# A change to a kernel

A Trainium2 kernel in raw Bass. Each change is traced through the code before it is run; then its result is given, and at the end why.

## The inputs

From the reference program:

~~~python
kernel_name = 'mk_seq_postln_d1_jaxref_r4_80aa3b'
~~~

The reference program's inputs, by name, type and shape:

~~~text
L0_attn_x: float32 [8, 512, 256]
L0_attn_ln1_w: float32 [256]
L0_attn_ln1_b: float32 [256]
L0_attn_Wqk: float32 [64, 256]
L0_attn_bqk: float32 [64]
L0_attn_Wv: float32 [512, 256]
L0_attn_bv: float32 [512]
L0_attn_Wg: float32 [512, 256]
L0_attn_bg: float32 [512]
L0_attn_Wo: float32 [256, 512]
L0_attn_bo: float32 [256]
L0_attn_ln2_w: float32 [256]
L0_attn_ln2_b: float32 [256]
L0_attn_gamma: float32 [4, 64]
L0_attn_beta: float32 [4, 64]
L0_attn_pos_emb: float32 [65]
L0_ffn_Wfc_s: float32 [256, 1024]
L0_ffn_bfc_s: float32 [1024]
L0_ffn_Wproj_s: float32 [1024, 256]
L0_ffn_bproj_s: float32 [256]
L0_ffn_Wr: float32 [256, 8]
L0_ffn_Wfc: float32 [8, 256, 1024]
L0_ffn_bfc: float32 [8, 1024]
L0_ffn_Wproj: float32 [8, 1024, 256]
L0_ffn_bproj: float32 [8, 256]
~~~

## The kernel

This version passes the check below. Parts that the changes do not touch are left out, as marked.

~~~python
from contextlib import ExitStack
import numpy as np
import concourse.bass as bass
from concourse import mybir
F32 = mybir.dt.float32
F32R = mybir.dt.float32r
BF16 = mybir.dt.bfloat16
I32 = mybir.dt.int32
U32 = mybir.dt.uint32
ALU = mybir.AluOpType
ACT = mybir.ActivationFunctionType
AX = mybir.AxisListType.X
P = 128
B, T, D = 8, 512, 256
N = B * T
QK = 64
E = 512
# ... lines 18 to 20 left out
NE = 8
KD = D // P
KE = E // P
KH = HID // P
TT = T // P
NT = N // P
S = 512
ST = S // P
# ... lines 29 to 35 stand in the diff
assert SMALL >= NE
# ... lines 37 to 42 stand in the diff
BR = LO + 1
RSQRT_SEED = float(0x5F3759DF)
BQK, GQ, GK, BQ, BK, L1W, L1B, BG = 0, 2, 4, 6, 8, 10, 12, 14
NVEC = 18
def is_int(n):
    return isinstance(n, int)
def size(r, small):
    return HT if (r >= BIG if is_int(r) else small) else ST
def tiles(r, small):
    if r >= BIG if is_int(r) else small:
        return BIG * (ST - HT) + r * HT
    return r * ST
def need(engine, sem, n):
    if not is_int(n) or n > 0:
        engine.wait_ge(sem, n)
class Links:
    def __init__(self, engine, sem):
        self.engine, self.sem, self.base, self.k, self.loop = engine, sem, 0, 0, None
# ... lines 61 to 66 left out
    def at(self, base):
# ... lines 68 to 84 left out
def moments(nc, link, st, mean, var, tmp):
    part = lambda i: st[:, :, i]
# ... lines 87 to 93 left out
def build(nc, a, out):
    ctx = ExitStack()
# ... lines 96 to 103 stand in the diff
        ident = keep("ident", [P, P], F32)
        ones2 = keep("ones2", [P, P], F32R)
# ... lines 106 to 117 left out
        bank = [ctx.enter_context(nc.psum_tensor(f"bank{i}", [P, 512], F32)) for i in range(8)]
        attention(nc, a, locals())
        experts(nc, a, out, locals())
def attention(nc, a, shared):
    ident, ones2, logits = (shared[k] for k in ("ident", "ones2", "logits"))
    wstage, wfc1, wpj1, bpj_raw, bpj = (shared[k] for k in ("wstage", "wfc1", "wpj1", "bpj_raw", "bpj"))
# ... lines 124 to 130 stand in the diff
        pair = lambda n, s: [sb(n + p, s, F32R) for p in "hl"]
        vec = sb("vec", [P, NVEC])
        rope = sb("rope", [P, 2, T])
        offs = sb("offs", [P, 2, T])
        bias = sb("bias", [P, G])
        ln2 = sb("ln2", [P, 2, D])
        wr = sb("wr", [P, KD, NE])
        wqk, wv, wg, wo = (pair(n, s) for n, s in (("wqk", [P, 2, KD, P]), ("wv", [P, KD, E]),
                                                   ("wg", [P, KD, E]), ("wo", [P, KE, D])))
        wrh, wrl = pair("wr", [P, KD, NE])
# ... lines 141 to 147 stand in the diff
        xT = sb("xT", [P, KD, T])
        v = sb("v", [P, TT, E])
# ... lines 150 to 174 left out
        raw_bv, raw_bo = raw[0:BR, 3584:3584 + E], shared["bpj_raw"][1 - SHW]
        ld_v0, ld_c0, ld_c1, ld_c = sem("norm_consts_loaded"), sem("bias_rows_loaded"), sem("rope_loaded"), sem("consts_loaded")
# ... lines 177 to 183 stand in the diff
        v_mm, v_ev, q_mm, q_ev, qkr_rd, heads_rd = (sem(n) for n in ("v_product", "v_ready", "qk_product", "qk_ready", "qk_roped", "heads_ready"))
        o_mm, o_ev, g_mm, g_ev = (sem(n) for n in ("o_product", "o_evacuated", "gate_product", "gate_ready"))
# ... lines 186 to 191 left out
        x1h_rd, x1l_rd, sh_st, x1_st = (sem(n) for n in ("x1h_ready", "x1l_ready", "parts_stored", "x1_stored"))
# ... lines 193 to 204 stand in the diff
        def steps(engine, step, last_in_loop=B - 1, end=B + 2):
# ... lines 206 to 215 left out
        def _(sp):
            sp.dma_start(x_in[:, :, :], bidx(x_view, 0)).then_inc(ld_x, 16)
            def load(done, *pairs):
                for dst, src in pairs:
                    sp.dma_start(dst, src).then_inc(done, 16)
# ... lines 221 to 224 left out
            load(ld_c1, (rope[:, :, :], a["rope"]))
            load(ld_w[2], (raw_g, a["wg"]))
# ... lines 227 to 233 stand in the diff
                sp.dma_start(bias[h * G:(h + 1) * G, :], skew).then_inc(ld_c, 16)
            def first_parts(n):
                done, dst = (((g_mm, 4 * B), (xTh[:, :, :], xTl[:, :, :])), ((o_mm, 2 * B), (uh[:, 0:KD, :], uh[:, KD:, :])))[n]
                sp.wait_ge(*done)
                sp.wait_ge(sh_st, 32 * (B - 2))
                for q in range(2):
                    sp.dma_start(dst[q].bitcast(F32), XHL[n].rearrange("p (q k n) -> q p k n", q=2, k=KD)[q]).then_inc(ld_xT[n], 16)
            def step(b):
                main, ahead, o, last = stages(b)
# ... lines 243 to 248 left out
                if last:
                    sp.wait_ge(x1_rd, c + 1)
                    sp.dma_start(bidx(x1_view, c), x1[:, :, :]).then_inc(x1_st, 16)
                    sp.dma_start(bidx(res_view, c), x1[:, :, :]).then_inc(x1_st, 16)
# ... lines 253 to 259 left out
                if last:
                    dst = XHL[bass.ds(c, 1)].rearrange("b p n -> (b p) n")
                    sp.wait_ge(x1h_rd, 2 * c + 2)
                    sp.dma_start(dst[:, 0:KD * T], x1h[:, :, :].bitcast(F32).rearrange("p k n -> p (k n)")).then_inc(sh_st, 16)
                    sp.wait_ge(x1l_rd, 2 * c + 2)
                    sp.dma_start(dst[:, KD * T:], x1l[:, :, :].bitcast(F32).rearrange("p k n -> p (k n)")).then_inc(sh_st, 16)
# ... lines 266 to 282 stand in the diff
                nc.gpsimd.memset(tile[:, :].bitcast(F32), 0.0).then_inc(zeroed, 1)
# ... lines 284 to 286 left out
            for c in range(2):
                w = (wfc1, wpj1)[c]
                src = wstage[:, c, :].rearrange("p (k n) -> p k n", k=w[0].shape[1])
                nc.gpsimd.tensor_scalar(w[0][:, :, :], src, 1.0, 0.0, ALU.mult, ALU.add).then_inc(split_s, 1)
                pool.wait_ge(split_s, 2 * c + 1)
                nc.gpsimd.tensor_tensor(w[1][:, :, :], src, w[0][:, :, :].bitcast(F32), ALU.subtract).then_inc(split_s, 1)
            pool.wait_ge(split_s, 4)
        @block.scalar
        def _(act):
# ... lines 296 to 307 left out
            def normed(o, i, k, done):
                for t in range(TT):
                    last = nc.scalar.activation(o[:, t, :], i[:, t, :], ACT.Identity, scale=rs[:, k + t:k + t + 1],
                                                bias=shift[:, k + t:k + t + 1])
                last.then_inc(done, 1)
# ... lines 313 to 319 left out
            def beside(*chunks):
                for j in chunks:
                    expert_chunk(j)
            def step(b):
                main, ahead, o, last = stages(b)
                at = lambda n: is_int(b) and b == n
# ... lines 326 to 404 left out
        def _(dve):
            link = Links(dve, dve_own)
            tt = nc.vector.tensor_tensor
            stt = nc.vector.scalar_tensor_tensor
            def norm(o, i, k):
                return nc.vector.tensor_scalar(o, i, mean[:, k:k + 1], rs[:, k:k + 1], ALU.subtract, ALU.mult)
            def rstd(lo, hi):
                moments(nc, link, st[:, lo:hi, :], mean[:, lo:hi], var[:, lo:hi], tmp[:, lo:hi])
                rsqrt(nc, link, rs[:, lo:hi], half[:, lo:hi], var[:, lo:hi], tmp[:, lo:hi])
            def stats(tiles, k, wait=None):
                for t, ap in enumerate(tiles):
                    if wait:
                        wait(t)
                    last = nc.vector.bn_stats(st[:, k + t, :], ap)
# ... lines 419 to 556 left out
        def _(pe):
# ... lines 558 to 594 left out
            def step(b):
                main, ahead, o, last = stages(b)
                c = b - 2
                at = lambda n: is_int(b) and b == n
# ... lines 599 to 656 left out
                def gate():
                    if at(0):
                        pe.wait_ge(wl_rd, 3)
                    for m in range(KE):
                        pe.wait_ge(v_ev, 4 * b + m + 1)
                        rows = slice(m * P, (m + 1) * P)
# ... lines 663 to 688 left out
                if main:
                    pe.wait_ge(kvl_rd, b + 1)
                    pe.wait_ge(lq_rd, 16 * b + 16)
                    for m in range(KE):
# ... lines 693 to 696 left out
                        rows = slice(m * P, (m + 1) * P)
# ... lines 698 to 727 left out
            pe.wait_ge(xn_ready, 1)
# ... lines 729 to 741 stand in the diff
        SHW = shared["SHW"]
        wfc = [[sb(f"wfc0{p}", [P, KD, HID], F32R) for p in "hl"]]
# ... lines 744 to 770 stand in the diff
        tri = sb("tri", [P, 2, P])
# ... lines 772 to 774 left out
        half = sb("mhalf", [P, 2 * TT], I32)
# ... lines 776 to 782 stand in the diff
        w_rd, bpj_rd = [sem(f"expert_{n}_split") for n in ("fc", "pj")], sem("expert_bias_split")
        t_mm, xh_rd, xl_rd = sem("slots_transposed"), sem("slots_hi_ready"), sem("slots_lo_ready")
        y_ev, y_out = sem("y_evacuated"), sem("results_scattered")
        cum_rd, tri_rd, st_rd = sem("counts_read"), sem("masks_ready"), sem("statistics_ready")
# ... lines 787 to 802 stand in the diff
        FIRST_T = PLAIN[0:6] + [("T", 0), ("T", 1)] + PLAIN[6:8]
        LATE = range(FIRST + ROUTED, SHARED + ROUTED)
        WITH_T = PLAIN[0:4] + [("T", 0)] + PLAIN[4:6] + [("T", 1)] + PLAIN[6:8]
        def side(r):
            return (r + FIRST) % 2
        def uses(r, i):
            return (r - side(i)) * 16
        def buffer(n, i, r):
            return i if r is not None else side(ROUTED) if late(n) else SHW
        def late(n):
# ... lines 813 to 825 stand in the diff
            blocks_fn(FIRST - 1, (FIRST - 1) % 2, FIRST_T, 0, r_next=0)
            blocks_fn(FIRST, side(0), WITH_T, 2, r=0, r_next=1)
# ... lines 828 to 838 left out
        def _(sp):
            def parts(n, i):
                src = XHL[bass.ds(n, 1)].rearrange("b p (q n) -> (b p) q n", q=2)
                for q, dst in enumerate((xh, xl)):
# ... lines 843 to 853 stand in the diff
                w = a["wall"][bass.ds(e, 1)].rearrange("e p a n -> (e p) a n")
# ... lines 855 to 870 stand in the diff
            expert(0, side(0))
            expert(1, side(1))
# ... lines 873 to 878 left out
            for c in range(2):
                sp.wait_ge(w_rd[c], ROUTED * 4)
                sp.dma_start(wstage[:, c, :], a["wall"][NE][:, c, :]).then_inc(ld_w[c], 16)
            sp.wait_ge(h_ev, LATE[0] * KH - KH)
            w = side(ROUTED)
# ... lines 884 to 917 stand in the diff
                pool.wait_ge((fc_mm, pj_mm)[c], (r + FIRST - 1) * KH)
                w = (wfc, wpj)[c][side(r)][0][:].rearrange("p k n -> p (k n)")
                n = KD * HID // 4
# ... lines 921 to 930 stand in the diff
        def _(act):
            def y_results(r, i, small=False):
                act.wait_ge(pj_mm, (r + FIRST + 1) * KH)
                act.wait_ge(meta_rd, r + 1)
                need(act, y_out, tiles(r, small) * 16)
                for t in range(size(r, small)):
                    nc.scalar.activation(y[:, t, :], yb[i][t // 2][:, t % 2 * D:t % 2 * D + D], ACT.Copy,
                                         scale=gate[i][:, t:t + 1]).then_inc(y_ev, 1)
            def tokens(n, i, plan, bank0, r=None, r_next=None, small=False):
                w = buffer(n, i, r)
                for k, (kind, j) in enumerate(plan):
                    b = fcb[(bank0 + k) % 4]
                    cols = slice(0, P * (ST if r is None else size(r, small)))
                    if kind == "T":
                        act.wait_ge(t_mm, r_next * 2 + j + 1)
# ... lines 946 to 948 left out
                    if j == 0 and (r is not None or late(n)):
                        act.wait_ge(ld_b[w], uses(ROUTED if late(n) else r, w) + 32)
# ... lines 951 to 963 left out
            def normed(b):
                act.wait_ge(st_rd, [b in rows_ for kind, rows_ in PIECES if kind == "rstd"].index(True) + 1)
                for t in range(TT):
                    at = b * TT + t
# ... lines 968 to 972 left out
            nc.scalar.activation(rt[1][:, :, :], rt[0][:, :, :], ACT.Exp).then_inc(e_rd, 1)
# ... lines 974 to 978 left out
        def _(dve):
            link = Links(dve, dve_own)
            tt, ts, stt, red = nc.vector.tensor_tensor, nc.vector.tensor_scalar, nc.vector.scalar_tensor_tensor, nc.vector.tensor_reduce
            per_expert = lambda ap: ap.rearrange("p (e t) -> p e t", e=1).to_broadcast([P, NE, NT])
            per_token = lambda ap: ap.rearrange("p (e t) -> p e t", t=1).to_broadcast([P, NE, NT])
            over_experts = lambda ap: ap.rearrange("p e t -> p t e")
            def shifted_logits():
                link(red(cnt[:, 0, :], logits[:, :, :], AX, ALU.max))
                tt(rt[0][:, :, :], logits[:, :, :].rearrange("p t e -> p e t"), per_expert(cnt[:, 0, :]), ALU.subtract).then_inc(d_rd, 1)
# ... lines 988 to 1000 left out
            def gates():
                tt(both[:, :], choice[0][:, :, :].rearrange("p e t -> p (e t)"), choice[1][:, :, :].rearrange("p e t -> p (e t)"),
                   ALU.add).then_inc(both_rd, 1)
# ... lines 1004 to 1011 stand in the diff
                nc.vector.tensor_copy(rt[3][:, :, :].rearrange("p e t -> p (e t)"), c[:, 0:NE * NT])
                link(nc.vector.tensor_copy(rt[1][:, :, :].rearrange("p e t -> p (e t)"), c[:, NE * NT:]))
                nc.vector.tensor_copy(cnt[:, 6, 0:1], rt[1][:, 0, 0:1]).then_inc(cum_rd, 1)
# ... lines 1015 to 1034 left out
            def slots_in_blocks():
# ... lines 1036 to 1044 left out
                link(tt(rt[2][:, :, :], rt[2][:, :, :], rt[1][:, :, :], ALU.add))
            def slots():
# ... lines 1047 to 1057 stand in the diff
                    link(tt(cmp, cst[:, BLOCK:BLOCK + n].rearrange("p (r k) -> p r k", k=1).to_broadcast([P, n, NE]),
                            first[:, :].rearrange("p (r k) -> p r k", r=1).to_broadcast([P, n, NE]), ALU.is_ge))
                    link(red(owner_f[:, lo:lo + n], cmp, AX, ALU.add))
                ts(owner[:, :], owner_f[:, :], -1.0, None, ALU.add).then_inc(own_rd, 1)
            def split_piece(r, i, piece, small):
                c, q = piece // 4, piece % 4
                n = KD * HID // 4
                if q == 0:
                    dve.wait_ge(ld_w[c], r * 16 + 16)
                    dve.wait_ge((fc_mm, pj_mm)[c], (r + FIRST - 1) * KH)
                w = [p[:].rearrange("p k n -> p (k n)")[:, q * n:(q + 1) * n] for p in (wfc, wpj)[c][i]]
                src = wstage[:, c, q * n:(q + 1) * n]
                if pool_splits(r, small):
                    dve.wait_ge(whi_rd[c], (r - BIG - 1) * 4 + q + 1)
                else:
                    link(nc.vector.tensor_copy(w[0], src))
                tt(w[1], src, w[0].bitcast(F32), ALU.subtract).then_inc(w_rd[c], 1)
# ... lines 1075 to 1093 stand in the diff
                    dve.wait_ge(ld_y[n - ROUTED], 16)
                for t in range(ST):
                    tok = acc[:, bass.ds((n - ROUTED if late(n) else n) * ST + t, 1), :].rearrange("p o d -> p (o d)")
                    shared_y = yb[i][t // 2][:, t % 2 * D:t % 2 * D + D]
                    if late(n):
                        tt(tok, shared_y, tok, ALU.add).then_inc(acc_rd, 1)
                    else:
                        nc.vector.tensor_copy(tok, shared_y).then_inc(acc_rd, 1)
            def total(piece, batch_rows):
                for b in batch_rows:
                    if piece == "sum":
                        dve.wait_ge(ld_y[b], 16)
                        tt(total_of[b], total_of[b], acc[:, b * TT:(b + 1) * TT, :].rearrange("p t d -> p (t d)"),
                           ALU.add).then_inc(tot_rd, 1)
                    if piece == "statistics":
                        if b < FIRST:
                            dve.wait_ge(tot_rd, b + 1)
                        else:
                            dve.wait_ge(acc_rd, b * TT + TT)
                        for t in range(TT):
                            last = nc.vector.bn_stats(st[:, b % 2 * TT + t, :], total_of[b][:, t * D:(t + 1) * D])
                if piece == "statistics":
                    link(last)
                if piece == "rstd":
                    b, n = batch_rows[0], len(batch_rows) * TT
                    at, now = slice(b % 2 * TT, b % 2 * TT + n), slice(b * TT, b * TT + n)
# ... lines 1120 to 1122 left out
                    stt(mean[:, now], m_now[:, at], -1.0, r_now[:, at], ALU.mult, ALU.mult).then_inc(st_rd, 1)
            def tokens(n, i, plan, bank0, r=None, r_next=None, small=False):
                for k, (kind, j) in enumerate(plan):
                    cols = slice(0, P * (ST if r is None else size(r, small)))
                    if kind == "T":
                        cols = slice(0, size(r_next, small) * P)
                        dve.wait_ge(xh_rd, r_next * 2 + j + 1)
                        tt(xl[1 - i][:, j, cols], fcb[(bank0 + k) % 4][:, cols], xh[1 - i][:, j, cols].bitcast(F32), ALU.subtract).then_inc(xl_rd, 1)
# ... lines 1131 to 1140 stand in the diff
                        split_piece(r_next, 1 - i, j, small)
                if r_next is not None:
# ... lines 1143 to 1155 left out
            dve.wait_ge(ld_c, 16)
# ... lines 1157 to 1160 left out
            dve.wait_ge(st_rd, [kind for kind, rows_ in PIECES].count("rstd"))
# ... lines 1162 to 1165 left out
        def _(pe):
            mm = nc.tensor.matmul
            def project(n, i, j, r, small):
                w = buffer(n, i, r)
                pe.wait_ge(hl_rd, n * KH + j + 1)
                if j == 0:
# ... lines 1172 to 1175 left out
                    if late(n) and n < LATE[0] + 2:
                        pe.wait_ge(y_ev, tiles(n - FIRST - 1, False))
                    elif late(n):
                        pe.wait_ge(acc_rd, (n - 1 - ROUTED) * ST)
                    elif r is None or (is_int(r) and r < 2):
                        need(pe, acc_rd, (n - 1) * ST)
                    else:
# ... lines 1183 to 1188 stand in the diff
                    if j == 0:
                        mm(o, ones2[:, :], bpj[w][:, :], start=t % 2 == 0, stop=False, skip_group_check=True)
                    hs = (hh[j % RING], hl[j % RING], hh[j % RING])
                    for p, ws in enumerate((1, 0, 0)):
                        last = mm(o, hs[p][:, cols], wpj[w][ws][:, j, :], start=False,
                                  stop=j == KH - 1 and p == 2, skip_group_check=True)
                last.then_inc(pj_mm, 1)
            def tokens(n, i, plan, bank0, r=None, r_next=None, small=False):
                w = buffer(n, i, r)
                before = PLAIN if r is None else FIRST_T if is_int(r) and r == 0 else WITH_T
                for k, (kind, j) in enumerate(plan):
                    if k >= 4:
# ... lines 1201 to 1203 left out
                        else:
                            pe.wait_ge(xl_rd, r_next * 2 + oj + 1)
# ... lines 1206 to 1209 left out
                        else:
                            pe.wait_ge(xl_rd, r * 2 + oj + 1)
# ... lines 1212 to 1220 stand in the diff
                        if r is None:
                            pe.wait_ge(ld_xT[i], ((n - ROUTED if late(n) else n) - i) * 16 + 32)
                        if late(n):
                            pe.wait_ge(w_rd[0], (ROUTED + 1) * 4)
# ... lines 1225 to 1229 left out
                    for c in range(KD):
                        for p, (ws, xs) in enumerate(((0, xl), (1, xh), (0, xh))):
                            last = mm(b[:, cols], wfc[w][ws][:, c, rows_], xs[i][:, c, cols], start=c == 0 and p == 0,
                                      stop=c == KD - 1 and p == 2)
                    last.then_inc(fc_mm, 1)
                    if is_int(n) and n == 1 and j == 4:
# ... lines 1236 to 1238 left out
                        pe.wait_ge(acc_rd, ST)
                        mm(c[:, 0:NE * NT], trib[:, 0, :], both[:, :], start=True, stop=True)
# ... lines 1241 to 1247 stand in the diff
                            project(n - 1, 1 - i, KH - 2 + j, None, small)
# ... lines 1249 to 1254 left out
MOST = N // HS
FULL = KEY + NE
# ... lines 1257 to 1264 stand in the diff
    route[:, FULL:FULL + MOST] = HS * np.concatenate([np.arange(0, MOST, 2), np.arange(1, MOST, 2)])
# ... lines 1266 to 1272 stand in the diff
    freq = np.float32(10000.0) ** (-np.arange(half, dtype=np.float32) / np.float32(half))
# ... lines 1274 to 1282 stand in the diff
    A, F = "L0_attn_", "L0_ffn_"
    halves = lambda x: np.concatenate([x[..., QK // 2:], x[..., :QK // 2]], -1)
# ... lines 1285 to 1291 left out
    rows = np.zeros((BR, 2, E), np.float32)
# ... lines 1293 to 1316 left out
~~~

## The check

Each version is built for the chip and then run in the instruction-level simulator with its race detector on. The run must end, and the outputs must be finite and agree with the reference within bounds. A version can fail by a data race, a semaphore race, a deadlock, NaN or inf, wrong values, a read of memory that it has not written, or a refusal by the build. The simulator fills memory that was never written with NaN and refuses most reads of bytes that still belong to an earlier tile.

## Change 1, to the kernel above

~~~diff
--- before.py
+++ after.py
@@ -29,7 +29,7 @@
 HS = S // 2
 HT = HS // P
 SHARED = N // S
-FIRST = SHARED - 2
+FIRST = SHARED - 4
 UNITS = (2 * N - NE) // HS + NE
 BIG = (UNITS - NE) // 2
 SMALL = UNITS - 2 * BIG
@@ -37,6 +37,7 @@
 ROUTED = BIG + SMALL
 assert ROUTED % 2 == 0
 SLOTS = UNITS * HS
+COLS = SLOTS // P
 ROW = D + 2
 EPS = 1e-5
 LO = 32
@@ -96,8 +97,7 @@
     def sem(name):
         return ctx.enter_context(nc.semaphore(name))
     XHL = nc.dram_tensor("x1_parts", (B, P, 2 * KD * T), F32, kind="Internal").ap()
-    X1D = nc.dram_tensor("x1_rows", (N, D), F32, kind="Internal").ap()
-    XS = nc.dram_tensor("slot_rows", (SLOTS, ROW), F32, kind="Internal").ap()
+    X1D = nc.dram_tensor("x1_rows", (N, ROW), F32, kind="Internal").ap()
     RES = nc.dram_tensor("residual_sums", (N + S, D), F32, kind="Internal").ap()
     with ctx:
         keep = lambda n, s, t: ctx.enter_context(nc.sbuf_tensor("k_" + n, s, t))
@@ -124,7 +124,7 @@
     xTh, xTl, uh, ld_xT = (shared[k] for k in ("xTh", "xTl", "uh", "ld_xT"))
     fc_mm, h_ev, hh_rd, hl_rd, pj_mm, bank = (shared[k] for k in ("fc_mm", "h_ev", "hh_rd", "hl_rd", "pj_mm", "bank"))
     bfc, SHW = shared["bfc"], shared["SHW"]
-    XHL, X1D, XS, RES = (shared[k] for k in ("XHL", "X1D", "XS", "RES"))
+    XHL, X1D, RES = (shared[k] for k in ("XHL", "X1D", "RES"))
     with ExitStack() as ctx:
         sb = lambda n, s, t=F32: ctx.enter_context(nc.sbuf_tensor("s_" + n, s, t))
         sem = lambda n: ctx.enter_context(nc.semaphore(n))
@@ -141,7 +141,6 @@
         bv2 = sb("bv2", [P, E], F32R)
         bo2 = sb("bo2", [P, D], F32R)
         ones_raw = sb("ones_raw", [P, P])
-        empty = sb("empty", [P, ROW])
         x_in = sb("x_in", [P, TT, D])
         x_res = sb("x_res", [P, TT, D])
         xn = sb("xn", [P, TT, D])
@@ -177,7 +176,7 @@
         ld_w = [sem(f"{n}_loaded") for n in ("wv", "wqk", "wg", "wo")]
         ld_x, ld_r = sem("x_loaded"), sem("residual_loaded")
         ld_s = sem("shared_weights_loaded")
-        filled = sem("slots_emptied")
+        filled = sem("spare_rows_filled")
         wh_rd, wl_rd, split_s = sem("weights_hi_ready"), sem("weights_lo_ready"), sem("shared_weights_split")
         dve_own, scale_rd = sem("vector_own"), sem("scales_ready")
         xn_ready, xT_mm, xT_ev, xTh_rd, xTl_rd = (sem(n) for n in ("xn_ready", "xT_transposed", "xT_evacuated", "xTh_ready", "xTl_ready"))
@@ -193,12 +192,9 @@
         tab_rd, zeroed = sem("tables_ready"), sem("bias_tiles_zeroed")
         block = ctx.enter_context(nc.Block())
         x_view = a["x"].rearrange("(b t p) d -> b p t d", b=B, p=P)
-        x1_view = X1D.rearrange("(b t p) d -> b p t d", b=B, p=P)
+        x1_view = X1D[:, 0:D].rearrange("(b t p) d -> b p t d", b=B, p=P)
         res_view = RES[0:N, :].rearrange("(b t p) d -> b p t d", b=B, p=P)
-        EMPTYINGS = B - 2
-        EMPTY_ROWS = SLOTS // P // EMPTYINGS
-        assert EMPTY_ROWS * EMPTYINGS * P == SLOTS
-        CONSTS = 7
+        CONSTS = 6
         def stages(b):
             is_main, ahead = (not is_int(b) or b < B), (not is_int(b) or b < B - 1)
             return is_main, ahead, not is_int(b) or 1 <= b <= B, not is_int(b) or 2 <= b <= B + 1
@@ -227,7 +223,7 @@
             sp.wait_ge(xn_ready, 1)
             sp.dma_start(x_in[:, :, :], bidx(x_view, 1)).then_inc(ld_x, 16)
             load(ld_w[3], (raw_o, a["wo"]))
-            load(ld_c, (ln2[:, :, :], a["ln2"]), (wr[:, :, :], a["wr"]), (empty[:, :], a["empty"]),
+            load(ld_c, (ln2[:, :, :], a["ln2"]), (wr[:, :, :], a["wr"]),
                  (bfc[SHW][:, :], a["bfc"][NE]), (bpj_raw[SHW][:, :], a["bproj"][NE]))
             skew = a["ext"][G - 1:G - 1 + (2 * G - 2) * G].rearrange("(j n) -> j n", n=2 * G - 2)[:, 0:G]
             for h in range(2):
@@ -266,17 +262,14 @@
                 if is_int(b) and b == 0:
                     sp.wait_ge(ld_c, 16 * CONSTS)
                     sp.dma_start(RES[N:, :].rearrange("(p r) d -> p r d", p=P),
-                                 empty[:, 0:D].rearrange("p (o d) -> p o d", o=1).to_broadcast([P, ST, D])).then_inc(filled, 16)
-                if not is_int(b) or b < EMPTYINGS:
-                    dst = XS.rearrange("(q r p) w -> q p r w", p=P, r=EMPTY_ROWS)[bass.ds(b, 1)].rearrange("q p r w -> (q p) r w")
-                    sp.dma_start(dst, empty[:, :].rearrange("p (o w) -> p o w", o=1).to_broadcast([P, EMPTY_ROWS, ROW])).then_inc(filled, 16)
+                                 ln2[:, 0:1, :].to_broadcast([P, ST, D])).then_inc(filled, 16)
                 if is_int(b) and b == 0:
                     sp.wait_ge(wl_rd, 4)
                     sp.dma_start(wstage[:, :, :], a["wall"][NE]).then_inc(ld_s, 16)
             steps(sp, step, B - 2)
             sp.wait_ge(x1_st, 32 * B)
             sp.wait_ge(sh_st, 32 * B)
-            sp.wait_ge(filled, 16 * EMPTYINGS + 16)
+            sp.wait_ge(filled, 16)
         @block.gpsimd
         def _(pool):
             for tile in (bv2, bo2, *bpj):
@@ -729,13 +722,13 @@
             transposes(xn, (7, 0), xT_mm)
             pe.wait_ge(tab_rd, 2)
             steps(pe, step, end=B + 3)
-STEP_LINKS, BLOCK_LINKS, SMALL_LINKS = 33, 10, 2
+STEP_LINKS, BLOCK_LINKS, SMALL_LINKS = 33, 11, 3
 def experts(nc, a, out, shared):
     ident, ones2, logits = (shared[k] for k in ("ident", "ones2", "logits"))
     wstage, wfc1, wpj1, bfc, bpj_raw, bpj = (shared[k] for k in ("wstage", "wfc1", "wpj1", "bfc", "bpj_raw", "bpj"))
     xTh, xTl, uh, ld_xT = (shared[k] for k in ("xTh", "xTl", "uh", "ld_xT"))
     fc_mm, h_ev, hh_rd, hl_rd, pj_mm, bank = (shared[k] for k in ("fc_mm", "h_ev", "hh_rd", "hl_rd", "pj_mm", "bank"))
-    XHL, X1D, XS, RES = (shared[k] for k in ("XHL", "X1D", "XS", "RES"))
+    XHL, X1D, RES = (shared[k] for k in ("XHL", "X1D", "RES"))
     with ExitStack() as ctx:
         sb = lambda n, s, t=F32: ctx.enter_context(nc.sbuf_tensor("s_" + n, s, t))
         sem = lambda n: ctx.enter_context(nc.semaphore(n))
@@ -744,27 +737,36 @@
         wpj = [[sb(f"wpj0{p}", [P, KH, D], F32R) for p in "hl"]]
         wfc.insert(SHW, wfc1)
         wpj.insert(SHW, wpj1)
-        rows = sb("rows", [P, NT, ROW])
         acc = sb("acc", [P, NT, D])
+        assert NT - FIRST * ST == NT // 2 and FIRST * TT * D <= 2 * NT * COLS
+        pick = acc[:, FIRST * ST:, :].rearrange("p t d -> p (t d)").bitcast(BF16).rearrange("p (i n) -> p i n", n=P)
+        until_map = sb("until_map", [P, 2 * NT * COLS])
+        codes = until_map[:, :].bitcast(BF16).rearrange("p (i n) -> p i n", n=2 * COLS)
+        sums = until_map[:, 0:FIRST * TT * D].rearrange("p (b n) -> p b n", b=FIRST)
         xh, xl = [xTh, uh[:, 0:KD, :]], [xTl, uh[:, KD:, :]]
-        xb = sb("xb", [P, ST, ROW])
+        xb = [sb(f"xb{i}", [P, ST, ROW]) for i in range(2)]
         RING = 4
         h = [sb(f"h{i}", [P, S]) for i in range(2)]
         hh = [sb(f"hh{i}", [P, S], F32R) for i in range(RING)]
         hl = [sb(f"hl{i}", [P, S], F32R) for i in range(RING)]
         y = sb("y", [P, ST, D])
-        dest = [sb(f"dest{i}", [P, ST], I32) for i in range(2)]
+        dest = sb("dest", [P, COLS], I32)
+        token = sb("token", [P, COLS], I32)
+        second, empty, code, found = (sb(n, [P, COLS]) for n in ("second", "empty", "code", "found"))
         gate = [sb(f"gate{i}", [P, ST]) for i in range(2)]
-        apart = sb("apart", [P, ST])
-        total_of = [rows[:, :, :].rearrange("p t n -> p (t n)")[:, b * TT * D:(b + 1) * TT * D] if b < FIRST else
+        step_gate = sb("step_gate", [P, ST])
+        gates2 = sb("gates2", [P, NT, 2])
+        total_of = [sums[:, b, :] if b < FIRST else
                     acc[:, b * TT:(b + 1) * TT, :].rearrange("p t d -> p (t d)") for b in range(B)]
         rt = [y[:, i, :].rearrange("p (e t) -> p e t", e=NE) for i in range(4)]
-        choice = [xb[:, i, 0:NE * NT].rearrange("p (e t) -> p e t", e=NE) for i in range(2)]
+        choice = [xb[0][:, i, 0:NE * NT].rearrange("p (e t) -> p e t", e=NE) for i in range(2)]
         both = sb("both", [P, NE * NT], BF16)
         cnt = sb("cnt", [P, 8, NT])
         small_t = sb("small", [P, max(NE * MOST, BIG * NE)])
         n_big, n_small, start_big, start_small = (sb(n, [P, NE]) for n in ("n_big", "n_small", "start_big", "start_small"))
-        pos = [sb(f"pos{i}", [P, NT], I32) for i in range(2)]
+        slot, slot_p, slot_c = (sb(n, [P, 2, NT]) for n in ("slot", "slot_p", "slot_c"))
+        slot_i = sb("slot_i", [P, 2, NT], I32)
+        iota = sb("iota", [P, P + COLS], BF16)
         owner_f = sb("owner_f", [P, ROUTED])
         owner = sb("owner", [P, ROUTED], I32)
         cst = sb("cst", [P, a["route"].shape[1]])
@@ -776,7 +778,7 @@
         mean, rs = sb("mmean", [P, NT]), sb("mrs", [P, NT])
         fcb, yb = [bank[i] for i in (0, 1, 4, 5)], [bank[2:4], bank[6:8]]
         ld_tri = sem("masks_loaded")
-        ld_c, ld_rows, ld_rows0 = sem("route_consts_loaded"), sem("rows_loaded"), sem("first_rows_loaded")
+        ld_c, gates_rd, gates_st = sem("route_consts_loaded"), sem("gates_ready"), sem("gates_stored")
         ld_w = [sem(f"expert_{n}_loaded") for n in ("fc", "pj")]
         ld_b, ld_xb, ld_y = [sem(f"expert_biases_loaded{i}") for i in range(2)], sem("slots_loaded"), [sem(f"results_loaded{i}") for i in range(B)]
         whi_rd = [sem(f"expert_{n}_hi_ready") for n in ("fc", "pj")]
@@ -787,16 +789,13 @@
         meta_rd = sem("slots_meta_ready")
         acc_rd = sem("acc_ready")
         e_rd, both_rd, cum_mm, own_rd = sem("exp_ready"), sem("choices_ready"), sem("counts_product"), sem("owners_ready")
-        d_rd, rows_rd = sem("logits_shifted"), sem("rows_ready")
-        sent = [[sem(f"rows_sent{i}{k}") for k in range(2)] for i in range(2)]
-        pos_rd = sem("slots_known")
+        d_rd = sem("logits_shifted")
+        hot_rd, map_mm, map_rd = sem("one_hots_ready"), sem("slot_map_product"), sem("slot_map_ready")
         dve_own = sem("vector_own2")
         tot_rd, o_rd, o_out = sem("totals_ready"), sem("out_ready"), sem("out_stored")
         last_rd = sem("last_row_ready")
         block = ctx.enter_context(nc.Block())
-        x1_view = X1D.rearrange("(t p) d -> p t d", p=P)
-        xs_view = (XS[0:BIG * S, :].rearrange("(r t p) w -> r p t w", t=ST, p=P),
-                   XS[BIG * S:, :].rearrange("(r t p) w -> r p t w", t=HT, p=P))
+        gate_view = X1D[:, D:].rearrange("(t p) w -> p t w", p=P)
         res_view = RES[0:N, :].rearrange("(b t p) d -> b p t d", b=B, p=P)
         out_view = out.rearrange("(b t p) d -> b p t d", b=B, p=P)
         PLAIN = [("fc", j) for j in range(KH)]
@@ -813,13 +812,14 @@
             return is_int(n) and n in LATE
         def pool_splits(r, small):
             return BIG < r <= ROUTED if is_int(r) else small
-        PIECES = [("sum", (0, 1)), ("statistics", (0, 1)), ("rstd", (0, 1)), ("sum", (2, 3)), ("statistics", (2, 3)),
-                  ("rstd", (2, 3)), ("sum", (4, 5)), ("statistics", (4, 5)), ("rstd", (4, 5)), ("statistics", (6,)), ("rstd", (6,)),
+        PIECES = [("sum", (0, 1)), ("statistics", (0, 1)), ("rstd", (0, 1)), ("sum", (2, 3)), ("statistics", (2, 3)), ("rstd", (2, 3)),
+                  ("statistics", (4,)), ("statistics", (5,)), ("rstd", (4, 5)), ("statistics", (6,)), ("rstd", (6,)),
                   ("statistics", (7,)), ("rstd", (7,))]
-        AFTER = [(-1, 3), (-1, 4), (-1, 5), (-1, 6), (-1, 7), (0, 0), (0, 2), (0, 3), (0, 4), (0, 5), (0, 6)]
-        SUMS = {(LATE[-1] + n, j): piece for (n, j), piece in zip(AFTER, PIECES)}
-        NORMS = {(LATE[-1] + n, j): b for b, (n, j) in enumerate([(-1, 7), (0, 0), (0, 2), (0, 3), (0, 6), (0, 7)])}
-        assert len(LATE) == 2 and FIRST == 6
+        AFTER = [(1, 0), (1, 2), (1, 3), (1, 5), (1, 6), (1, 7), (2, 2), (3, 2), (3, 3), (3, 4), (3, 5)]
+        SUMS = {(LATE[0] + n, j): piece for (n, j), piece in zip(AFTER, PIECES)}
+        NORMS = {(LATE[0] + n, j): b for b, (n, j) in enumerate([(1, 5), (1, 6), (2, 1), (2, 3), (3, 5), (3, 6), (3, 7)])}
+        assert len(LATE) == 4 and FIRST == 4
+        HOT = -(-2 * NT // 6)
         def order(blocks_fn, engine):
             for n in range(1, FIRST - 1):
                 blocks_fn(n, n % 2, PLAIN, 0)
@@ -843,11 +843,12 @@
                     sp.dma_start(dst[i][:, :, :].bitcast(F32).rearrange("p k n -> p (k n)"), src[:, q, :]).then_inc(ld_xT[i], 16)
             sp.dma_start(cst[:, :], a["route"]).then_inc(ld_c, 16)
             sp.dma_start(tri[:, :, :], a["tri"]).then_inc(ld_tri, 16)
-            sp.dma_start(rows[:, 0:ST, 0:D], x1_view[:, 0:ST, :]).then_inc(ld_rows0, 16)
-            sp.dma_start(rows[:, ST:, 0:D], x1_view[:, ST:, :]).then_inc(ld_rows, 16)
             for n in range(2, FIRST):
                 sp.wait_ge(fc_mm, (n - 1) * KH)
                 parts(n, n % 2)
+                if n == 2:
+                    sp.wait_ge(gates_rd, 1)
+                    sp.dma_start(gate_view, gates2[:, :, :]).then_inc(gates_st, 16)
             sp.wait_ge(own_rd, 1)
             def expert(r, i, small=False):
                 e = sp.value_load(owner[0:1, bass.ds(r, 1)], min_val=0, max_val=NE - 1)
@@ -855,16 +856,6 @@
                 for c in range(2):
                     need(sp, w_rd[c], r * 4)
                     sp.dma_start(wstage[:, c, :], w[:, c, :]).then_inc(ld_w[c], 16)
-                    if c == 0:
-                        if is_int(r) and r == 0:
-                            for k in range(2):
-                                for part in range(2):
-                                    sp.wait_ge(sent[k][part], 16 * NT // 2)
-                        need(sp, t_mm, r * 2)
-                        need(sp, meta_rd, r)
-                        nt = size(r, small)
-                        src = xs_view[0][bass.ds(r, 1)] if nt == ST else xs_view[1][bass.ds(r - BIG, 1)]
-                        sp.dma_start(xb[:, 0:nt, :], src.rearrange("r p t w -> (r p) t w")).then_inc(ld_xb, 16)
                 sp.wait_ge(h_ev, (r + FIRST - 1) * KH)
                 sp.dma_start(bfc[i][:, :], a["bfc"][bass.ds(e, 1)].rearrange("e p n -> (e p) n")).then_inc(ld_b[i], 16)
                 sp.dma_start(bpj_raw[i][:, :], a["bproj"][bass.ds(e, 1)].rearrange("e p n -> (e p) n")).then_inc(ld_b[i], 16)
@@ -884,34 +875,31 @@
             sp.dma_start(bfc[w][:, :], a["bfc"][NE]).then_inc(ld_b[w], 16)
             sp.dma_start(bpj_raw[w][:, :], a["bproj"][NE]).then_inc(ld_b[w], 16)
             for n in LATE:
+                if n == LATE[2]:
+                    sp.wait_ge(y_out, 16 * UNITS * HT)
+                    for b in range(B):
+                        sp.dma_start(total_of[b].rearrange("p (t d) -> p t d", t=TT), res_view[b]).then_inc(ld_y[b], 16)
                 sp.wait_ge(fc_mm, (n - 1) * KH)
                 parts(n - ROUTED, n % 2)
-            sp.wait_ge(y_out, 16 * UNITS * HT)
-            for b in range(B):
-                sp.dma_start(total_of[b].rearrange("p (t d) -> p t d", t=TT), res_view[b]).then_inc(ld_y[b], 16)
             sp.wait_ge(last_rd, TT)
             sp.dma_start(out_view[B - 1], acc[:, (B - 1) * TT:, :]).then_inc(o_out, 16)
             sp.wait_ge(o_out, 16 * B)
         @block.gpsimd
         def _(pool):
-            pool.wait_ge(pos_rd, 1)
-            pool.wait_ge(ld_rows0, 16)
-            pool.wait_ge(ld_rows, 16)
-            for m, (k, part) in enumerate(((0, range(NT)), (1, range(NT // 2)), (1, range(NT // 2, NT)))):
-                tiles_ = slice(part.start, part.stop)
-                if k:
-                    pool.wait_ge(sent[0][m - 1], 16 * len(part))
-                nc.gpsimd.tensor_scalar(rows[:, tiles_, D], cst[:, TOK:TOK + NT][:, tiles_], 1.0, 0.0, ALU.mult, ALU.add)
-                nc.gpsimd.tensor_scalar(rows[:, tiles_, D + 1], cnt[:, 4 + k, tiles_], 1.0, 0.0, ALU.mult, ALU.add).then_inc(rows_rd, 1)
-                pool.wait_ge(rows_rd, m + 1)
-                for t in part:
-                    pool.indirect_dma_start(XS, bass.IndirectOffsetOnAxis(pos[k][:, t:t + 1].bitcast(U32), 0),
-                                            rows[:, t, :], None).then_inc(sent[k][2 * t // NT], 16)
+            def gather(r, i):
+                need(pool, ld_xb, tiles(r, False) * 16)
+                need(pool, t_mm, (r - 1) * 2)
+                need(pool, meta_rd, r - 1)
+                for t in range(size(r, False)):
+                    at = tiles(r, False) + t
+                    pool.indirect_dma_start(xb[i][:, t, :], None, X1D, bass.IndirectOffsetOnAxis(token[:, at:at + 1].bitcast(U32), 0),
+                                            bounds_check=N - 1).then_inc(ld_xb, 16)
             def scatter(r, i):
                 need(pool, y_out, tiles(r, False) * 16)
                 for t in range(size(r, False)):
-                    pool.wait_ge(y_ev, tiles(r, False) + t + 1)
-                    pool.indirect_dma_start(RES, bass.IndirectOffsetOnAxis(dest[i][:, t:t + 1].bitcast(U32), 0), y[:, t, :], None,
+                    at = tiles(r, False) + t
+                    pool.wait_ge(y_ev, at + 1)
+                    pool.indirect_dma_start(RES, bass.IndirectOffsetOnAxis(dest[:, at:at + 1].bitcast(U32), 0), y[:, t, :], None,
                                             bounds_check=N + S - 1, compute_op=ALU.add).then_inc(y_out, 16)
             def weights_hi(r, c):
                 pool.wait_ge(ld_w[c], r * 16 + 16)
@@ -921,10 +909,16 @@
                 for q in range(4):
                     cols = slice(q * n, (q + 1) * n)
                     nc.gpsimd.tensor_scalar(w[:, cols], wstage[:, c, cols], 1.0, 0.0, ALU.mult, ALU.add).then_inc(whi_rd[c], 1)
+            pool.wait_ge(map_rd, 1)
+            pool.wait_ge(gates_st, 16)
+            for r in range(3):
+                gather(r, side(r))
             for r in range(ROUTED):
                 if pool_splits(r + 2, False):
                     weights_hi(r + 2, 0)
                 scatter(r, side(r))
+                if r + 3 < ROUTED:
+                    gather(r + 3, side(r + 3))
                 if pool_splits(r + 2, False):
                     weights_hi(r + 2, 1)
         @block.scalar
@@ -1004,8 +998,8 @@
                 link(tt(cnt[:, 7, :], cnt[:, 2, :], cnt[:, 3, :], ALU.add))
                 link(nc.vector.reciprocal(cnt[:, 7, :], cnt[:, 7, :]))
                 for k in range(2):
-                    last = tt(cnt[:, 4 + k, :], cnt[:, 2 + k, :], cnt[:, 7, :], ALU.mult)
-                link(last)
+                    last = tt(gates2[:, :, k], cnt[:, 2 + k, :], cnt[:, 7, :], ALU.mult)
+                last.then_inc(gates_rd, 1)
             def counts():
                 dve.wait_ge(cum_mm, 1)
                 c = yb[0][0]
@@ -1047,11 +1041,30 @@
                 for k in range(2):
                     link(tt(rt[k][:, :, :], choice[k][:, :, :], rt[2][:, :, :], ALU.mult))
                 for k in range(2):
-                    last = red(cnt[:, 6 + k, :], over_experts(rt[k][:, :, :]), AX, ALU.add)
+                    last = red(slot[:, k, :], over_experts(rt[k][:, :, :]), AX, ALU.add)
                 link(last)
-                for k in range(2):
-                    last = nc.vector.tensor_copy(pos[k][:, :], cnt[:, 6 + k, :])
-                last.then_inc(pos_rd, 1)
+                link(nc.vector.tensor_copy(slot_i[:, :, :], slot[:, :, :]))
+                link(nc.vector.tensor_single_scalar(slot_i[:, :, :], slot_i[:, :, :], P - 1, ALU.bitwise_and))
+                link(nc.vector.tensor_copy(slot_p[:, :, :], slot_i[:, :, :]))
+                link(tt(slot_c[:, :, :], slot[:, :, :], slot_p[:, :, :], ALU.subtract))
+            def one_hots(j):
+                for i in range(j * HOT, min(j * HOT + HOT, 2 * NT)):
+                    k, t = divmod(i, NT)
+                    ts(pick[:, i, :], iota[:, 0:P], slot_p[:, k, t:t + 1], None, ALU.is_equal)
+                    ts(codes[:, i, 0:COLS], iota[:, P:], slot_c[:, k, t:t + 1], float((t + 1) * (1 - 2 * k)), ALU.is_equal, ALU.mult)
+                    ts(codes[:, i, COLS:], iota[:, P:], slot_c[:, k, t:t + 1], cst[:, ROW_NO:ROW_NO + 1],
+                       ALU.is_equal, ALU.mult).then_inc(hot_rd, 1)
+            def slot_map():
+                dve.wait_ge(map_mm, 1)
+                signed, row = bank[6][:, 0:COLS], bank[6][:, COLS:2 * COLS]
+                ts(second[:, :], signed, 0.0, None, ALU.is_lt)
+                ts(empty[:, :], signed, 0.0, None, ALU.is_equal)
+                link(nc.vector.tensor_copy(found[:, :], signed))
+                link(stt(code[:, :], found[:, :], -1.0, signed, ALU.mult, ALU.max))
+                link(stt(found[:, :], code[:, :], float(P), row, ALU.mult, ALU.add))
+                ts(token[:, :], found[:, :], -float(P + 1), 0.0, ALU.add, ALU.max)
+                link(tt(code[:, :], empty[:, :], cst[:, SPARE:SPARE + COLS], ALU.mult))
+                stt(dest[:, :], found[:, :], -float(P + 1), code[:, :], ALU.add, ALU.add).then_inc(map_rd, 1)
             def owners():
                 for k, (lo, n, first) in enumerate(((0, BIG, start_big), (BIG, SMALL, start_small))):
                     cmp = small_t[:, 0:n * NE].rearrange("p (r e) -> p r e", e=NE)
@@ -1075,19 +1088,23 @@
             def slots_meta(r, i, small):
                 nt = size(r, small)
                 if not late(r + FIRST):
-                    dve.wait_ge(ld_xb, r * 16 + 16)
-                    need(dve, y_out, tiles(r - 1, small) * 16)
-                    link(stt(apart[:, 0:nt], xb[:, 0:nt, D], float(N), cst[:, APART:APART + nt], ALU.is_ge, ALU.mult))
-                    tt(dest[i][:, 0:nt], apart[:, 0:nt], xb[:, 0:nt, D], ALU.add)
-                    nc.vector.tensor_copy(gate[i][:, 0:nt], xb[:, 0:nt, D + 1]).then_inc(meta_rd, 1)
+                    dve.wait_ge(ld_xb, (tiles(r, small) + nt) * 16)
+                    need(dve, y_ev, tiles(r - 1, small))
+                    first, other = xb[i][:, 0:nt, D], xb[i][:, 0:nt, D + 1]
+                    is_second = second[:, bass.ds(tiles(r, small), nt)]
+                    link(tt(step_gate[:, 0:nt], other, first, ALU.subtract))
+                    link(tt(step_gate[:, 0:nt], step_gate[:, 0:nt], is_second, ALU.mult))
+                    tt(gate[i][:, 0:nt], step_gate[:, 0:nt], first, ALU.add).then_inc(meta_rd, 1)
                 dve.wait_ge(ld_b[i], uses(r, i) + 32)
                 link(nc.vector.tensor_copy(bpj[i][0:BR, :], bpj_raw[i][:, :]))
                 tt(bpj[i][LO:BR, :], bpj_raw[i][LO:BR, :], bpj[i][LO:BR, :].bitcast(F32), ALU.subtract).then_inc(bpj_rd, 1)
             def masks():
                 dve.wait_ge(ld_tri, 16)
                 nc.vector.tensor_copy(trib[:, :, :], tri[:, :, :]).then_inc(tri_rd, 1)
+                nc.vector.tensor_copy(iota[:, :], cst[:, IOTA:IOTA + P + COLS])
             beside = {(1, 0): lambda: choose(0), (1, 1): lambda: choose(1), (1, 2): lambda: (masks(), gates()),
-                      (1, 4): counts, (1, 5): starts, (1, 6): slots_in_blocks, (1, 7): slots, (2, 0): owners}
+                      (1, 4): counts, (1, 5): starts, (1, 6): slots_in_blocks, (1, 7): slots, (2, 0): lambda: (one_hots(0), owners()),
+                      **{(2, j): lambda j=j: one_hots(j) for j in range(1, 6)}, (2, 7): slot_map}
             def shared_result(n, i):
                 dve.wait_ge(pj_mm, (n + 1) * KH)
                 if late(n):
@@ -1131,10 +1148,12 @@
                         continue
                     dve.wait_ge(hh_rd, n * KH + j + 1)
                     tt(hl[j % RING][:, cols], h[j % 2][:, cols], hh[j % RING][:, cols].bitcast(F32), ALU.subtract).then_inc(hl_rd, 1)
-                    if is_int(n) and (n, j) in beside:
+                    if is_int(n) and n == 1 and (n, j) in beside:
                         beside[n, j]()
                     if j == 1 and (r is None or (is_int(r) and r == 0)) and not (is_int(n) and n in (0, LATE[0])):
                         shared_result(n - 1, 1 - i)
+                    if is_int(n) and n == 2 and (n, j) in beside:
+                        beside[n, j]()
                     if is_int(n) and (n, j) in SUMS:
                         total(*SUMS[n, j])
                     if r_next is not None:
@@ -1183,6 +1202,8 @@
                         pe.wait_ge(y_ev, tiles(r - 1, small))
                     if is_int(n) and n == 2:
                         pe.wait_ge(cum_rd, 1)
+                    if is_int(n) and n == 3:
+                        pe.wait_ge(map_rd, 1)
                 for t in range(ST if r is None else size(r, small)):
                     o = yb[i][t // 2][:, t % 2 * D:t % 2 * D + D]
                     cols = slice(t * P, (t + 1) * P)
@@ -1212,9 +1233,9 @@
                     b = fcb[(bank0 + k) % 4]
                     if kind == "T":
                         if j == 0:
-                            pe.wait_ge(ld_xb, r_next * 16 + 16)
+                            pe.wait_ge(ld_xb, (tiles(r_next, small) + size(r_next, small)) * 16)
                         for t in range(size(r_next, small)):
-                            last = nc.tensor.transpose(b[:, t * P:(t + 1) * P], xb[:, t, j * P:(j + 1) * P], ident[:, :])
+                            last = nc.tensor.transpose(b[:, t * P:(t + 1) * P], xb[1 - i][:, t, j * P:(j + 1) * P], ident[:, :])
                         last.then_inc(t_mm, 1)
                         continue
                     if j == 0:
@@ -1241,7 +1262,16 @@
                         mm(c[:, NE * NT:], trib[:, 1, :], both[:, :], start=True, stop=True).then_inc(cum_mm, 1)
                     if j >= 2:
                         project(n, i, j - 2, r, small)
-                    elif not (is_int(n) and n == 1):
+                    if is_int(n) and n == 2 and j >= 2:
+                        if j == 2:
+                            pe.wait_ge(acc_rd, 2 * ST)
+                        lo, hi = (j - 2) * HOT, min((j - 1) * HOT, 2 * NT)
+                        pe.wait_ge(hot_rd, hi)
+                        for m in range(lo, hi):
+                            last = mm(bank[6][:, 0:2 * COLS], pick[:, m, :], codes[:, m, :], start=m == 0, stop=m == 2 * NT - 1)
+                        if hi == 2 * NT:
+                            last.then_inc(map_mm, 1)
+                    if j < 2 and not (is_int(n) and n == 1):
                         if is_int(n) and n == LATE[0]:
                             project(n - 1, 1 - i, KH - 2 + j, ROUTED - 1, small)
                         elif r is None:
@@ -1257,8 +1287,10 @@
 BEFORE = FULL + MOST
 BLOCK = BEFORE + NE * NE
 TOK = BLOCK + BIG
-APART = TOK + NT
-GO_ON = APART + ST
+IOTA = TOK + NT
+SPARE = IOTA + P + COLS
+ROW_NO = SPARE + COLS
+GO_ON = ROW_NO + 1
 def constants():
     route = np.zeros((P, GO_ON + NE * NT), np.float32)
     route[:, KEY:KEY + NE] = NE - np.arange(NE)
@@ -1266,7 +1298,10 @@
     route[:, BEFORE:BEFORE + NE * NE] = np.tril(np.ones((NE, NE)), -1).reshape(-1)
     route[:, BLOCK:BLOCK + BIG] = np.arange(BIG)
     route[:, TOK:TOK + NT] = np.arange(P)[:, None] + P * np.arange(NT)
-    route[:, APART:APART + ST] = P * np.arange(ST)
+    route[:, IOTA:IOTA + P] = np.arange(P)
+    route[:, IOTA + P:SPARE] = P * np.arange(COLS)
+    route[:, SPARE:ROW_NO] = N + (P + 1) + P * (np.arange(COLS) % ST) + np.arange(P)[:, None]
+    route[:, ROW_NO] = np.arange(P) + 1
     route[:, GO_ON:] = (np.arange(NE * NT) % NT != 0)
     tri = np.stack([np.triu(np.ones((P, P)), 1), np.ones((P, P))], 1).astype(np.float32)
     half = QK // 2
@@ -1274,9 +1309,7 @@
     angle = (np.arange(T, dtype=np.float32)[:, None] * freq[None, :]).T.astype(np.float64)
     cos, sin = np.cos(angle), np.sin(angle)
     rope = np.stack([np.concatenate([cos] * 4), np.concatenate([-sin, sin] * 2)], 1).astype(np.float32)
-    empty = np.zeros((P, ROW), np.float32)
-    empty[:, D] = N + np.arange(P)
-    return {"route": route, "tri": tri, "rope": rope, "empty": empty, "ident": np.eye(P, dtype=np.float32),
+    return {"route": route, "tri": tri, "rope": rope, "ident": np.eye(P, dtype=np.float32),
             "ones": np.ones((P, P), np.float32)}
 def layout(i):
     f = {k: np.asarray(v) for k, v in i.items()}
~~~

### Trace

1. Hunks in order.
 - `FIRST` 6→4; `COLS`; `X1D` widened to `ROW`, `XS` dropped; `empty` tile dropped.
 - `CONSTS` 7→6; RES spare rows filled from `ln2`; slot emptying removed.
 - `BLOCK_LINKS`, `SMALL_LINKS` +1.
 - `rows` replaced by `until_map`; `pick` laid over `acc`; `xb` doubled; `dest`, `token`, `second` for all columns.
 - New semaphores `gates_rd`, `gates_st`, `hot_rd`, `map_mm`, `map_rd`; `PIECES`, `AFTER`, `NORMS` rewritten.
 - SP stores gates, no longer loads `xb`, loads results before `LATE[2]`; Pool gathers.
 - DVE: `gates`, `slots`, `one_hots`, `slot_map`, `slots_meta`. PE: map matmuls in bank 6, new waits. Constants follow.

2. Numbers. UNITS=31+8=39, BIG=15, SMALL=9, ROUTED=24, SLOTS=9984, COLS=78, NT=32, LATE=28..31. The assert: 32-16=16=NT/2, and 4·4·256=4096 ≤ 2·32·78=4992. `pick`: 16·256 fp32 = 8192 bf16 = 64·128. `codes`: 4992 fp32 = 9984 bf16 = 64·156. Shapes hold.

3. Space. `rows` gave 32·258·4=33024 bytes; `until_map` takes 19968, the second `xb` 4128, and the small tiles and longer `cst` only a few KiB. The expert phase shrinks.

4. Attention. The `ld_c` DMAs are now ln2, wr, bfc, bpj_raw and two skews: six, matching `CONSTS = 6`. One `filled` DMA remains, and `sp.wait_ge(filled, 16)` matches. The fill reads `ln2` after the `16 * CONSTS` wait. Spare rows hold finite data that is never output. X1D columns 0:D come from `x1_view`, complete at `x1_st` 32·B.

5. Who writes X1D columns D and D+1? `sp.dma_start(gate_view, gates2[:, :, :])` after `gates_rd`. SP reaches it at n=2 after `fc_mm` 8, and DVE raises `gates_rd` at (1,2). Pool waits `gates_st` 16 and `map_rd` before any gather, so every gathered word is written.

6. Slot map arithmetic. Is bf16 exact? `iota` holds 0..127 and 128·(0..77), the latter seven significant bits; codes are ±1..32 and row numbers 1..128. All are exact. `slot_p` is slot & 127, `slot_c` the remainder, so out[p,c] belongs to slot 128c+p. A used slot gives found = 128(t+1)+(p+1); minus 129 that is 128t+p, the token. An empty slot gives token max(-129,0)=0 and dest N+128(c%4)+p, at most 4607, inside `N + S - 1`. Columns match `tiles`: r=15 gives 30+30=60=BIG·4.

7. PSUM operands in `slot_map`: `signed` and `row` each appear as the only PSUM input of their instruction, alongside SBUF `found` or `code`. Links separate each dependent step; `second` and `empty` are written before the first linked instruction, whose wait covers them before their readers.

8. Bank 6. Who else owns it? `yb[1]` is banks 6 and 7, used by n=1, then n=3. At (2,2) PE waits `acc_rd` 2·4=8, raised by `shared_result(1)` at DVE (2,1), which reads those banks. n=3 waits `map_rd` at its first `project`. n=2's own projections use banks 2 and 3. Only m=0 has start=True and no other group opens in bank 6, so the accumulation survives.

9. HOT=-(-64//6)=11. DVE runs `one_hots(0..5)` at (2,0)..(2,5), making 11,22,...,55,64. PE at j=2..7 waits `hot_rd` 11..55,64; j=7 covers 55..63 and raises `map_mm`. DVE waits for it at (2,7). Can these block? PE (2,7) projects j=5, needing hl of (2,5), already made. `shared_result(1)` needs `pj_mm` 16, made by PE at (2,0) and (2,1), before PE's `acc_rd` wait. No cycle.

10. Aliases. `choice` lies in `xb[0]`; its last reader is `slots` at (1,7), before `map_rd`, hence before gather(0). `pick` covers acc tiles 16..31; shared results before the late blocks write only tiles 0..15. `sums` and those acc tiles are reloaded only after `y_out` 16·78, which follows the gathers, hence the map.

11. Gather reuse of `xb`. gather(2) writes `xb[0]` after `t_mm` 2 and `meta_rd` 1: block 0's transposes and gate reads. gather(r+3) asks `t_mm` (r+2)·2 and `meta_rd` r+2, covering the earlier user r+1. Does one `ld_xb` mix DMAs? Each gather first waits tiles(r)·16, so all older ones have landed; consumers wait for the block's full count. The DMA rule that a semaphore shared by DMAs in flight can mislead, which the Trainium skill gives, does not bite here.

12. Pool blocking. gather(2) precedes scatter(0), yet its inputs come from n=3: transposes of gather(0)'s rows, `meta_rd` from DVE. In the steady state gather(r+3) needs events of block r, while scatter(r) needs block r+1. `weights_hi(r+2, 0)` needs block r's fc. No later event is needed by an earlier one.

13. Waits removed with SP's `xb` load: `sent`, `t_mm`, `meta_rd`. Did `meta_rd` also protect `bpj_raw[i]`, which `slots_meta(r-2)` reads? SP still waits `w_rd[1]` r·4, the split of expert r-1, done by DVE in block r-2 after that read in block r-3. This orders it.

14. `slots_meta`: gate buffer reuse needs y_results(r-2); `need(dve, y_ev, tiles(r-1, small))` gives it. Links: the old form had one in the metadata, now two, so 10→11 and 2→3 agree. The sign of the code selects first or second gate.

15. Scatter duplicates: a column holds one expert, so tokens differ; spares differ by p, and by c%4 within a block. Earlier blocks are waited by `y_out`.

16. Tail. SP issues parts(28), parts(29), then waits `y_out`, then loads. `shared_result(28)` at (29,1) needs `ld_y[4]`; the last scatter needs y_results(23) in n=28, which needs none of it. Statistics 4 at (30,2) needs `acc_rd` 20 from (29,1); 5 at (31,2) needs 24 from (30,1); 6 at (31,4) needs 28 from (31,1). Norms trail their rstd: batch 0 at (29,5) after (29,3), batch 4 at (31,5) after (31,3), batch 6 at (31,7) after (31,5). PIECES has 13 entries, AFTER 11, the same split as before. `NORMS` grew from 6 to 7; how the left-out act tail treats the rest is not printed.

17. Weighing. No printed line shows a race, cycle or wrong value. The riskiest access is the gather overwriting `xb`; `need(pool, t_mm, (r - 1) * 2)` with `need(pool, meta_rd, r - 1)` closes it. The hidden tail after `NORMS` is the residual doubt. The forecast is a pass.

Verdict before the run: it passes the check (chance of passing: 80 in 100).

### Result

The version passed the check. It also gave the right result on a Trainium2 chip.

## Why change 1 passed

A near version deadlocked:

~~~text
DeadlockException: Deadlock detected!
simulate(): machine quiescent with 44 timeline(s) still parked — deadlock:
  core 0 I-3367: parked on SemWait { wait: SyncWait { sync_type: semaphore, id: 102, ant_name: Some("fc_product"), wait_mode: sem_ge_imm, wait_value: Some(240), wait_reg: None }, receive_overhead_ns: 0 }
  core 0 I-5126: parked on SemWait { wait: SyncWait { sync_type: semaphore, id: 105, ant_name: Some("hl_ready"), wait_mode: sem_ge_imm, wait_value: Some(234), wait_reg: None }, receive_overhead_ns: 8 }
[cut]
~~~

From that version to this one:

~~~diff
--- before.py
+++ after.py
@@ -876,9 +876,10 @@
             sp.dma_start(bpj_raw[w][:, :], a["bproj"][NE]).then_inc(ld_b[w], 16)
             for n in LATE:
+                if n == LATE[2]:
+                    sp.wait_ge(y_out, 16 * UNITS * HT)
+                    for b in range(B):
+                        sp.dma_start(total_of[b].rearrange("p (t d) -> p t d", t=TT), res_view[b]).then_inc(ld_y[b], 16)
                 sp.wait_ge(fc_mm, (n - 1) * KH)
                 parts(n - ROUTED, n % 2)
-            sp.wait_ge(y_out, 16 * UNITS * HT)
-            for b in range(B):
-                sp.dma_start(total_of[b].rearrange("p (t d) -> p t d", t=TT), res_view[b]).then_inc(ld_y[b], 16)
             sp.wait_ge(last_rd, TT)
             sp.dma_start(out_view[B - 1], acc[:, (B - 1) * TT:, :]).then_inc(o_out, 16)
~~~

The easiest break was the tail's load order. SP now waits `sp.wait_ge(y_out, 16 * UNITS * HT)`, 1248, and issues the `ld_y` loads under `if n == LATE[2]`, before the `fc_mm` wait of block 30. They need only the last scatter, whose results come from block 28.

The first user is DVE at (29,0): `AFTER` places `("sum", (0, 1))` there, and `total` waits `ld_y[0]` 16.

In the near version the loads followed the whole `LATE` loop. Its message shows `fc_product` awaited at 240 = (31-1)·8, SP's wait before parts of block 31. It also shows `hl_ready` awaited at 234 = 29·8+1+1, the value that PE's `project` of block 29, j=1, waits for.

DVE's wait is not among the printed lines, but the code fixes it: PE's `project` of j=0 had already waited for 233, so `hl_rd` stood at 233, and after that increment at (29,0) DVE waits `ld_y[0]`, which only SP's unissued loads raise. So PE cannot finish block 29, `fc_mm` stays below 240, SP never reaches the loads, and DVE never gets `ld_y[0]`.

The rule comes from the code, and the message confirms the two ends: each engine takes its waits in program order, so a load placed behind a wait that depends on its own consumer closes a cycle. In the new place SP waits on nothing past block 28 before the loads.

The trace in hindsight. The forecast was right. Step 16 decided it: "SP issues parts(28), parts(29), then waits `y_out`, then loads", with the last scatter coming from block 28.

It began with `shared_result(28)` at (29,1) and `ld_y[4]`, and passed over the earlier user, the sum at (29,0) on `ld_y[0]`; the same line serves both. Step 17 gave the `xb` gather as the riskiest access, while the near version broke at the load order.



Step 16's open point on the left-out activation tail after `NORMS` grew to 7 is settled by the pass, and by the right result on the chip. Steps 13 and 14 also leaned on neighbours partly left out.

To carry over. When statistics or sums are moved earlier in a software-pipelined tail, find the first wait on each load's semaphore. Then check that the issuing queue reaches that load without first waiting on work behind the consumer.
